# A change to a kernel

A Trainium2 kernel in Tile for eight cores. Each change is traced through the code before it is run; then its result is given, and at the end why.

## The inputs

From the reference program:

~~~python
kernel_name = 'mk_xattn_ffn_d1_seqx_r8_0a059a'
~~~

The reference program's inputs, by name, type and shape, before any split over the cores:

~~~text
x: bfloat16 [4, 256, 256]
ctx_1024: bfloat16 [4, 256, 128]
L0_xattn_in_proj_w: bfloat16 [256, 128]
L0_xattn_conv_w: bfloat16 [256, 4]
L0_xattn_conv_b: bfloat16 [256]
L0_xattn_x_proj_w: bfloat16 [40, 256]
L0_xattn_dt_proj_w: bfloat16 [256, 8]
L0_xattn_dt_proj_b: bfloat16 [256]
L0_xattn_A_log: bfloat16 [256, 16]
L0_xattn_D: bfloat16 [256]
L0_ffn_Wg: bfloat16 [256, 8]
L0_ffn_w1: bfloat16 [8, 256, 1024]
L0_ffn_w2: bfloat16 [8, 1024, 256]
~~~

## The kernel

This version passes the check below.

~~~python
from concourse import mybir
import concourse.bass as bass
ALU = mybir.AluOpType
ACT = mybir.ActivationFunctionType
ENG = mybir.EngineType
BF = mybir.dt.bfloat16
F32 = mybir.dt.float32
RG = [list(range(8))]
AX = mybir.AxisListType.X
def input_shard_spec():
    batch = ("core_b", "hbm")
    return {
        "x": (batch, None, None),
        "ctx_1024": (batch, None, None),
        "L0_xattn_dt_proj_w": ("core_a", None),
        "L0_xattn_dt_proj_b": ("core_a",),
        "L0_xattn_A_log": ("core_a", None),
        "L0_xattn_D": ("core_a",),
        "L0_ffn_w1": (("core_a", "core_b", "hbm"), None, None),
        "L0_ffn_w2": (("core_a", "core_b", "hbm"), None, None),
    }
NCH = 2
CAP = 320.0
EPS = 1e-5
CHUNKS = [(0, 64), (64, 64), (128, 64), (192, 64)]
WIDTHS = [128, 64, 32, 32]
GROUPS = [(s, t) for s in range(4) for t in (0, 8)]
def kernel(tc, ins, outs):
    nc = tc.nc
    with tc.sbuf_pool(name="sb", bufs=1) as sb, tc.sbuf_pool(name="wk", bufs=2) as wk, tc.psum_pool(name="ps", bufs=1) as ps, tc.tile_pool(name="dram", bufs=1, space=bass.MemoryType.DRAM) as dram:
        ev = [sb.tile([128, 2, 8, 64], BF, name="ev0"), sb.tile([128, 8, 2, 64], BF, name="ev1")]
        rl = [sb.tile([128, 8, n], F32, name=f"rl{c}") for c, n in enumerate((20, 10))]
        red = [sb.tile([128, 8, n], BF, name=f"red{i}") for i, n in enumerate(WIDTHS)]
        fin = [sb.tile([128, 8, n], BF, name=f"fin{i}") for i, n in enumerate(WIDTHS)]
        with tc.collective(replica_groups=RG, shared_outs=[t[:] for t in ev + rl + red + fin], sems=14) as cc:
            with tc.manual_schedule(engines={ENG.PE, ENG.DVE, ENG.Activation, ENG.Pool, ENG.SP}):
                body(tc, nc, ins, outs[0], sb, wk, ps, dram, cc, ev, rl, red, fin)
def body(tc, nc, ins, out, sb, wk, ps, dram, cc, ev, rl, red, fin):
    x, ctx = ins["x"], ins["ctx_1024"]
    V, S, T, P = nc.vector, nc.scalar, nc.tensor, nc.gpsimd
    ident = sb.tile([128, 128], BF, name="ident")
    ones = sb.tile([128, 256], BF, name="ones")
    V.memset(ones[:], 1.0)
    P.affine_select(out=ident[:], in_=ones[:, 0:128], compare_op=ALU.is_equal, fill=0.0, base=0, pattern=[[-1, 128]], channel_multiplier=1)
    x2w = [sb.tile([128, 3, 64], BF, name=f"x2w{s}") for s in range(2)]
    sqw = [sb.tile([128, 3, 64], BF, name=f"sqw{s}") for s in range(2)]
    x2b = sb.tile([128, 2, 64], BF, name="x2b")
    sqb = sb.tile([128, 2, 64], BF, name="sqb")
    x2 = [t[:, 1, :] for t in x2w] + [x2b[:, k, :] for k in range(2)]
    sq = [t[:, 1, :] for t in sqw] + [sqb[:, k, :] for k in range(2)]
    for s in range(2):
        V.memset(sqw[s][:, 0:3:2, :], 0.0)
    ctx_sb = sb.tile([128, 2, 128], BF, name="ctx_sb")
    nc.sync.dma_start(out=ctx_sb[:], in_=ctx[0].rearrange("(t p) d -> p t d", p=128))
    ip = sb.tile([128, 2, 128], BF, name="ip")
    nc.sync.dma_start(out=ip[:], in_=ins["L0_xattn_in_proj_w"].rearrange("(t p) d -> p t d", p=128))
    cw = sb.tile([128, 2, 4], BF, name="cw")
    nc.sync.dma_start(out=cw[:], in_=ins["L0_xattn_conv_w"].rearrange("(t p) k -> p t k", p=128))
    al = sb.tile([128, 16], BF, name="al")
    nc.sync.dma_start(out=al[:], in_=ins["L0_xattn_A_log"][:, :])
    xp = sb.tile([40, 256], BF, name="xp")
    nc.sync.dma_start(out=xp[:], in_=ins["L0_xattn_x_proj_w"][:, :])
    dtw = sb.tile([128, 8], BF, name="dtw")
    nc.sync.dma_start(out=dtw[:], in_=ins["L0_xattn_dt_proj_w"][:, :])
    cb = sb.tile([128, 2], BF, name="cb")
    nc.sync.dma_start(out=cb[:], in_=ins["L0_xattn_conv_b"].rearrange("(t p) -> p t", p=128))
    dtb = sb.tile([128, 1], BF, name="dtb")
    nc.sync.dma_start(out=dtb[:], in_=ins["L0_xattn_dt_proj_b"].rearrange("(p o) -> p o", o=1))
    dv = sb.tile([128, 1], BF, name="dv")
    nc.sync.dma_start(out=dv[:], in_=ins["L0_xattn_D"].rearrange("(p o) -> p o", o=1))
    xf = sb.tile([128, 2, 256], BF, name="xf")
    nc.sync.dma_start(out=xf[:], in_=x[0].rearrange("(t p) d -> p t d", p=128))
    w1 = sb.tile([128, 2, 1024], BF, name="w1")
    for q in range(2):
        nc.sync.dma_start(out=w1[:, :, q * 512:(q + 1) * 512], in_=ins["L0_ffn_w1"][0].rearrange("(t p) f -> p t f", p=128)[:, :, q * 512:(q + 1) * 512])
    wg = sb.tile([128, 2, 8], BF, name="wg")
    nc.sync.dma_start(out=wg[:], in_=ins["L0_ffn_Wg"].rearrange("(t p) k -> p t k", p=128))
    w2 = sb.tile([128, 8, 256], BF, name="w2")
    nc.sync.dma_start(out=w2[:], in_=ins["L0_ffn_w2"][0].rearrange("(t p) d -> p t d", p=128))
    S.preload_act_table_set("natural_log_exp_and_others")
    an = sb.tile([128, 16], BF, name="an")
    S.activation(an[:], al[:], ACT.Exp)
    S.preload_act_table_set("silu_and_others")
    def keep_busy(n):
        wps = ps.tile([128, 256], F32, name="wps", tag="out", bufs=2)
        for _ in range(n):
            T.matmul(wps[:], ones[:, 0:128], ones[:], start=True, stop=True)
    pidt = nc.tensor.partition_id()
    keep_busy(4)
    pid = nc.vector.partition_id()
    cwf = sb.tile([128, 8], F32, name="cwf")
    dg = sb.tile([128, 8, 128], BF, name="dg")
    cen = sb.tile([128, 128], BF, name="cen")
    V.memset(cen[:], 1.0 / 256)
    ncen = sb.tile([128, 128], BF, name="ncen")
    V.memset(ncen[:], -1.0 / 256)
    xin = sb.tile([128, 2, 4 + 256], BF, name="xin")
    V.memset(xin[:, :, 0:4], 0.0)
    wgx = sb.tile([128, 2, 9], BF, name="wgx")
    V.memset(wgx[:], 1.0 / 256)
    epsc = sb.tile([128, 2], F32, name="epsc")
    V.memset(epsc[:, 0:1], EPS)
    V.memset(epsc[:, 1:2], -0.5)
    onesf = sb.tile([128, 8], F32, name="onesf")
    V.memset(onesf[:], 1.0)
    zb = sb.tile([128, 9, 16], BF, name="zb")
    zc = zb[:, 0:8, 15]
    P.memset(zb[:], 0.0)
    P.affine_select(out=zc, in_=ones[:, 0:8], compare_op=ALU.is_ge, fill=0.0, base=0, pattern=[[-16, 8]], channel_multiplier=1)
    P.affine_select(out=zc, in_=zc, compare_op=ALU.is_ge, fill=0.0, base=15, pattern=[[16, 8]], channel_multiplier=-1)
    zf = zb[:].rearrange("p e t -> p (e t)")
    for s in range(2):
        P.memset(x2w[s][:, 0:3:2, :], 0.0)
    same, other, ust, ustf, upper = [sb.tile([128, 128], BF, name=n) for n in ("same", "other", "ust", "ustf", "upper")]
    xo = sb.tile([128, 2], BF, name="xo")
    yo = sb.tile([128, 4], BF, name="yo")
    P.memset(yo[:], 0.0)
    P.memset(xo[:], 0.0)
    P.memset(same[:], 0.0)
    for o in range(2):
        P.memset(same[64 * o:64 * o + 64, 64 * o:64 * o + 64], 1.0)
    P.tensor_tensor(other[:], ones[:, 0:128], same[:], op=ALU.subtract)
    P.affine_select(out=ust[:], in_=same[:], compare_op=ALU.is_gt, fill=0.0, base=0, pattern=[[1, 128]], channel_multiplier=-1)
    P.affine_select(out=ustf[:], in_=ones[:, 0:128], compare_op=ALU.is_gt, fill=0.0, base=0, pattern=[[1, 128]], channel_multiplier=-1)
    P.memset(upper[:, 0:64], 0.0)
    P.memset(upper[:, 64:128], 1.0)
    dA, db, hh = [], [], []
    for s, (_, w) in enumerate(CHUNKS):
        dA.append(sb.tile([128, 16, w + 2], F32, name=f"dA{s}"))
        db.append(sb.tile([128, 16, w + 2], BF, name=f"db{s}"))
        hh.append(sb.tile([128, 16, w + 2], BF, name=f"hh{s}"))
    sel = sb.tile([128, 128, 16], BF, name="sel")
    selA = sb.tile([128, 128, 16], BF, name="selA")
    idw = ident[:].rearrange("p (e t) -> p t e", t=16).unsqueeze(3).broadcast_to([128, 16, 8, 16])
    for q in range(2):
        r = slice(8 * q, 8 * q + 8)
        P.tensor_tensor(selA[:, 64 * q:64 * q + 64].rearrange("p (t e) n -> p t e n", e=8), idw[:, r], an[:].unsqueeze(1).unsqueeze(1).broadcast_to([128, 8, 8, 16]), op=ALU.mult)
    idc = sb.tile([128, 128], BF, name="idc")
    V.tensor_tensor(idc[:], ident[:], cen[:], op=ALU.subtract)
    eA, eB = [sb.tile([128, 4], BF, name=n) for n in ("eA", "eB")]
    P.memset(eA[:], 0.0)
    P.memset(eB[:], 0.0)
    V.tensor_copy(sel[:, 0:64].rearrange("p (t e) n -> p t e n", e=8), idw[:, 0:8])
    pt = ps.tile([128, 256], BF, name="pt", tag="pre", bufs=2)
    for t in range(2):
        T.transpose(pt[:, t * 128:(t + 1) * 128], ctx_sb[:, t, :], ident[:])
    cT = sb.tile([128, 256], BF, name="cT")
    V.tensor_copy(cT[:], pt[:])
    keep_busy(1)
    pip = ps.tile([128, 256], BF, name="pip", tag="pre", bufs=2)
    for t in range(2):
        T.transpose(pip[:, t * 128:(t + 1) * 128], ip[:, t, :], ident[:])
    V.tensor_copy(cwf[:], cw[:].rearrange("p t k -> p (t k)"))
    ipT = sb.tile([128, 256], BF, name="ipT")
    V.tensor_copy(ipT[:], pip[:])
    V.tensor_scalar(dg[:, 0, :], ident[:], cwf[:, 0:1], None, op0=ALU.mult)
    keep_busy(2)
    pxi = [ps.tile([128, 256], F32, name=f"pxi{t}", tag="bc", bufs=3) for t in range(2)]
    for t in range(2):
        T.matmul(pxi[t][:], ipT[:, t * 128:(t + 1) * 128], cT[:], start=True, stop=True)
    for i in range(1, 4):
        V.tensor_scalar(dg[:, i, :], ident[:], cwf[:, i:i + 1], None, op0=ALU.mult)
    V.tensor_copy(xin[:, 0, 4:132], pxi[0][:, 0:128])
    V.tensor_copy(xin[:, 0, 132:], pxi[0][:, 128:256])
    S.copy(xin[:, 1, 4:], pxi[1][:])
    for i in range(4, 8):
        V.tensor_scalar(dg[:, i, :], ident[:], cwf[:, i:i + 1], None, op0=ALU.mult)
    px = ps.tile([128, 2, 40], BF, name="px", tag="pre", bufs=2)
    for t in range(2):
        T.transpose(px[:, t, :], xp[:, t * 128:(t + 1) * 128], ident[0:40, 0:40])
    pd = ps.tile([8, 128], BF, name="pd", tag="pre", bufs=2)
    T.transpose(pd[:], dtw[:], ident[:])
    xr = sb.tile([128, 256], BF, name="xr")
    dd = sb.tile([128, 128], BF, name="dd")
    dvf = sb.tile([128, 1], F32, name="dvf")
    dtbf = sb.tile([128, 1], F32, name="dtbf")
    pu = [ps.tile([128, 256], F32, name=f"pu{t}", tag=("out", "y")[t], bufs=2 - t) for t in range(2)]
    u = sb.tile([128, 2, 256], BF, name="u")
    wdt = sb.tile([128, 2, 128], BF, name="wdt")
    xpr = sb.tile([128, 2, 2, 8, 16], BF, name="xpr")
    pdt = ps.tile([128, 2, 128], F32, name="pdt", tag="bc", bufs=3)
    for t in range(2):
        for l0, w in ((0, 128), (128, 128)) if t == 0 else ((0, 256),):
            for k in range(4):
                T.matmul(pu[t][:, l0:l0 + w], dg[:, t * 4 + k, :], xin[:, t, l0 + k + 1:l0 + k + 1 + w], start=(k == 0), stop=(k == 3))
        S.activation(u[:, t, :], pu[t][:], ACT.Silu, bias=cb[:, t:t + 1])
    dtT = sb.tile([8, 128], BF, name="dtT")
    V.tensor_copy(dtT[:], pd[:])
    V.tensor_copy(dtbf[:], dtb[:])
    for t in range(2):
        T.matmul(pdt[:, t, :], xp[0:8, t * 128:(t + 1) * 128], dtT[:], start=True, stop=True)
    S.preload_act_table_set("natural_log_exp_and_others")
    for t in range(2):
        V.tensor_copy(xpr[:, t], px[:, t, 8:40].rearrange("p (j n) -> p j n", j=2).unsqueeze(2).broadcast_to([128, 2, 8, 16]))
    V.tensor_copy(wdt[:], pdt[:])
    keep_busy(1)
    pxt = ps.tile([128, 256], BF, name="pxt", tag="pre", bufs=2)
    for t in range(2):
        T.transpose(pxt[:, t * 128:(t + 1) * 128], xf[:, t, bass.ds((pidt // 4) * 128, 128)], ident[:])
    xT = sb.tile([128, 256], BF, name="xT")
    pdl = ps.tile([128, 256], F32, name="pdl", tag="out", bufs=2)
    for t in range(2):
        T.matmul(pdl[:], wdt[:, t, :], u[:, t, :], start=(t == 0), stop=(t == 1))
    pbc = ps.tile([128, 2, 256], F32, name="pbc", tag="y", bufs=1)
    for j in range(2):
        for t in range(2):
            T.matmul(pbc[:, j, :], xpr[:, t, j].rearrange("p a n -> p (a n)"), u[:, t, :], start=(t == 0), stop=(t == 1))
    vb = sb.tile([128, 256], F32, name="vb")
    dl = sb.tile([128, 256], BF, name="dl")
    du = sb.tile([128, 256], BF, name="du")
    uo = sb.tile([128, 256], BF, name="uo")
    bc = sb.tile([128, 2, 256], BF, name="bc")
    parts = [slice(0, 64), slice(128, 256), slice(64, 128)]
    def half(c):
        return parts[c]
    def delta_s(c):
        S.activation(vb[:, half(c)], vb[:, half(c)], ACT.Exp)
        S.activation(vb[:, half(c)], vb[:, half(c)], ACT.Ln, bias=1.0)
    def delta_l(c):
        V.scalar_tensor_tensor(dl[:, half(c)], pdl[:, half(c)], dtbf[:], vb[:, half(c)], op0=ALU.add, op1=ALU.max)
    def delta_u(c):
        V.tensor_tensor(du[:, half(c)], dl[:, half(c)], uo[:, half(c)], op=ALU.mult)
    w1c = sb.tile([128, 2, 1024], BF, name="w1c")
    center_ev = []
    def center(t, q, tag="pre", bufs=2):
        pc = ps.tile([128, 512], F32, name="pc", tag=tag, bufs=bufs)
        T.matmul(pc[:], idc[:], w1[:, t, q * 512:(q + 1) * 512], start=True, stop=False)
        T.matmul(pc[:], ncen[:], w1[:, 1 - t, q * 512:(q + 1) * 512], start=False, stop=True)
        center_ev.append((w1c[:, t, q * 512:(q + 1) * 512], pc[:]))
    zr = sb.tile([128, 1], F32, name="zr")
    nzr = sb.tile([128, 1], F32, name="nzr")
    zm = sb.tile([128, 1], F32, name="zm")
    zn = sb.tile([128, 256], F32, name="zn")
    sz = sb.tile([128, 256], F32, name="sz")
    st = sb.tile([128, 6], F32, name="st")
    mv = sb.tile([128, 2], F32, name="mv")
    P.tensor_copy(sel[:, 64:128].rearrange("p (t e) n -> p t e n", e=8), idw[:, 8:16])
    for s in range(4):
        P.memset(dA[s][:, :, 0:2], 0.0)
        P.memset(db[s][:, :, 0:2], 0.0)
    V.tensor_copy(xT[:], pxt[:])
    V.tensor_copy(xr[:].unsqueeze(1), xf[:, bass.ds(pid // 4, 1), :])
    V.tensor_scalar(vb[:], pdl[:], dtbf[:], 30.0, op0=ALU.add, op1=ALU.min)
    delta_s(0)
    delta_s(2)
    V.tensor_copy(uo[:].unsqueeze(1), u[:, bass.ds(pid // 4, 1), :])
    V.bn_stats(st[:], xr[:])
    V.bn_aggr(mv[:], st[:])
    center(0, 0)
    S.copy(*center_ev.pop())
    center(1, 0)
    delta_l(0)
    V.tensor_copy(dvf[:], dv[:])
    delta_u(0)
    delta_l(2)
    V.tensor_copy(bc[:, 0, :], pbc[:, 0, :])
    pys, hcs, pdus, yms = {}, {}, {}, {}
    def gr(g):
        s, t0 = GROUPS[g]
        l0, w = CHUNKS[s]
        return s, t0, 8, l0, w
    def bc_dA(g):
        s, t0, nt, l0, w = gr(g)
        tag, bufs = ("out", 2) if g == 5 else ("bc", 3)
        pdb = ps.tile([128, nt, w], F32, name="pdb", tag=tag, bufs=bufs)
        for t in range(t0, t0 + nt):
            T.matmul(pdb[:, t - t0, :], selA[:, t * 8:(t + 1) * 8, :].rearrange("p e n -> p (e n)"), dl[:, l0:l0 + w], start=True, stop=True)
        return pdb
    def ex_dA(g, pdb):
        s, t0, nt, l0, w = gr(g)
        S.activation(dA[s][:, t0:t0 + nt, 2:], pdb[:], ACT.Exp, scale=-1.0)
    def bc_du(g):
        s, t0, nt, l0, w = gr(g)
        tag, bufs = ("out", 2) if g == 5 else ("bc", 3)
        pdu = ps.tile([128, nt, w], F32, name="pdu", tag=tag, bufs=bufs)
        for t in range(t0, t0 + nt):
            T.matmul(pdu[:, t - t0, :], sel[:, t * 8:(t + 1) * 8, :].rearrange("p e n -> p (e n)"), du[:, l0:l0 + w], start=True, stop=True)
        pdus[g] = pdu
    def ev_du(g):
        s, t0, nt, l0, w = gr(g)
        d = wk.tile([128, nt, w], BF, name="dub", bufs=3)
        S.copy(d[:], pdus[g][:])
        pdus[g] = d
    def bm(g, eng=V):
        s, t0, nt, l0, w = gr(g)
        eng.tensor_tensor(db[s][:, t0:t0 + nt, 2:], pdus[g][:] if g < 5 else pdus[g], bc[:, 0, l0:l0 + w].unsqueeze(1).broadcast_to([128, nt, w]), op=ALU.mult)
    def spread_du():
        dud = dram.tile([2, 128, 64], BF, name="dud")
        nc.sync.dma_start(out=dud[:].rearrange("c p l -> p c l"), in_=du[:, 128:256].rearrange("p (c l) -> p c l", c=2))
        for c, t0 in ((0, 8), (1, 0)):
            n = 16 - t0
            d = sb.tile([128, n, 64], BF, name=f"dus{c}")
            nc.sync.dma_start(out=d[:], in_=dud[c].rearrange("(e t) l -> e t l", t=16)[:, t0:16].unsqueeze(1).broadcast_to([8, 16, n, 64]))
            for k in range(n // 8):
                pdus[5 + c + k] = d[:, 8 * k:8 * k + 8]
    def scan(g):
        s, t0, nt, l0, w = gr(g)
        r = slice(t0, t0 + nt)
        V.tensor_tensor_scan(hh[s][:, r, :].rearrange("p t l -> p (t l)"), dA[s][:, r, :].rearrange("p t l -> p (t l)"), db[s][:, r, :].rearrange("p t l -> p (t l)"), 0.0, ALU.mult, ALU.add)
    def carry(g):
        s, t0, nt, _, _ = gr(g)
        wp = CHUNKS[s - 1][1] + 2
        P.tensor_copy(db[s][:, t0:t0 + nt, 1:2], hh[s - 1][:, t0:t0 + nt, wp - 1:wp])
    def cm(g, eng):
        s, t0, nt, l0, w = gr(g)
        hc = wk.tile([128, nt, w], BF, name="hc", bufs=4)
        eng.tensor_tensor(hc[:], hh[s][:, t0:t0 + nt, 2:], bc[:, 1, l0:l0 + w].unsqueeze(1).broadcast_to([128, nt, w]), op=ALU.mult)
        hcs[g] = hc
    def ysum(g):
        s, t0, nt, l0, w = gr(g)
        if t0 == 0:
            pys[s] = ps.tile([128, w], F32, name="py", tag="y", bufs=1)
            T.matmul(pys[s][:], dd[:], uo[:, l0:l0 + w], start=True, stop=False)
        for t in range(t0, t0 + nt):
            T.matmul(pys[s][:], zf[:, 15 - t:143 - t], hcs[g][:, t - t0, :], start=False, stop=(t == 15))
    every = [ev[0][:, s] for s in range(2)] + [ev[1][:, :, k] for k in range(2)]
    def finish_ym(s):
        l0, w = CHUNKS[s]
        ym = wk.tile([128, w], F32, name="ym")
        V.tensor_tensor(ym[:], pys[s][:], sz[:, l0:l0 + w], op=ALU.mult)
        yms[s] = ym
    def finish_x2(s, eng):
        l0, w = CHUNKS[s]
        xs = x2[s]
        eng.tensor_tensor(xs, yms[s][:], xT[:, l0:l0 + w], op=ALU.add)
        inc = cc.remote_dma_broadcast_einops(every[s], xs, remote_sem=cc.sems[s], repeat="R p f -> S p R f")
        cc.wait_inc(cc.sems[s], inc, acquire=[every[s]])
    hs = [sb.tile([128, 8, 256], BF, name=f"hs{s}") for s in range(2)]
    hsb = sb.tile([128, 8, 4, 128], BF, name="hsb")
    def rhs(s, t):
        return every[s][:, 4 * t:4 * t + 4]
    def relu(dst, src, eng):
        if eng == "A":
            S.activation(dst, src, ACT.Relu)
        else:
            V.tensor_scalar(dst, src, 0.0, None, op0=ALU.max)
    def up(s, fp, eng="A", tag="pre", mid=None):
        ph = ps.tile([128, 2, 4, 64], F32, name="ph", tag=tag, bufs={"pre": 2, "bc": 3}[tag])
        for j in range(2):
            f = 2 * fp + j
            for t in range(2):
                T.matmul(ph[:, j], w1c[:, t, f * 128:(f + 1) * 128], rhs(s, t), start=(t == 0), stop=(t == 1))
            if mid and j == 0:
                mid()
        if s < 2:
            dst = hs[s][:, 2 * fp:2 * fp + 2, :].rearrange("p f (b l) -> p f b l", b=4)
        else:
            dst = hsb[:, 2 * fp:2 * fp + 2, :, 64 * (s - 2):64 * (s - 1)]
        if eng:
            relu(dst, ph[:], eng)
        return dst, ph[:]
    def down(s, bp, po, f0=0, f1=8):
        for f in range(f0, f1):
            T.matmul(po, hs[s][:, f, 128 * bp:128 * bp + 128], w2[:, f, :], start=(f == 0), stop=(f == 7))
    mask = [sb.tile([128, 4, 1], BF, name=f"mask{c}") for c in range(2)]
    gall = sb.tile([128, 4, 1], F32, name="gall")
    pls = [sb.tile([128, n], F32, name=f"pls{c}") for c, n in enumerate((20, 10))]
    wgh = sb.tile([128, 9], BF, name="wgh")
    def plog(c):
        pl = ps.tile([128, 20 - 10 * c], F32, name="pl", tag="y", bufs=1)
        for k in range(2 - c):
            win = bass.ds(((pidt + 1) % 2) * 64, 128)
            xk, sk = [(w[k][:].rearrange("p a l -> p (a l)")[:, win] if c == 0 else b[:].rearrange("p a l -> p (a l)")) for w, b in ((x2w, x2b), (sqw, sqb))]
            T.matmul(pl[:, 10 * k:10 * k + 9], xk, wgh[:], start=True, stop=True)
            T.matmul(pl[:, 10 * k + 9:10 * k + 10], sk, cen[:, 0:1], start=True, stop=True)
        S.copy(pls[c][:], pl[:])
    def share(c):
        inc = cc.remote_dma_broadcast_einops(rl[c][:], pls[c][:], remote_sem=cc.sems[12 + c], repeat="R p f -> S p R f")
        cc.wait_inc(cc.sems[12 + c], inc, acquire=[rl[c][:]])
    rmk = [sb.tile([128, 4, 1], F32, name=f"rmk{c}") for c in range(2)]
    kept = sb.tile([128, 4, 1], F32, name="kept")
    mk = [mask[0][:], kept[:]]
    rt, mx, var, ex = [[sb.tile([128, 4, n], F32, name=f"{m}{c}") for c in range(2)] for m, n in (("rt", 10), ("mx", 8), ("var", 1), ("ex", 8))]
    rth = sb.tile([128, 2, 2, 20], F32, name="rth")
    def own(tile):
        return tile[:, :, bass.ds(pid, 1)]
    def total_logits(c):
        if c == 0:
            V.tensor_tensor(rth[:].rearrange("p b o n -> p (b o) n"), rl[0][:, 0:4, :], rl[0][:, 4:8, :], op=ALU.add)
            V.tensor_tensor(rt[0][:].rearrange("p (b k) n -> p b (k n)", b=2), rth[:, :, 0, :], rth[:, :, 1, :], op=ALU.add)
        else:
            V.tensor_tensor(rt[1][:], rl[1][:, 0:4, :], rl[1][:, 4:8, :], op=ALU.add)
    def top2(c):
        v = var[c]
        V.tensor_tensor(v[:], rt[c][:, :, 8:9], rt[c][:, :, 8:9], op=ALU.mult)
        V.max(mx[c][:, 0, :], rt[c][:, 0, 0:8])
        V.max(mx[c][:, 1, :], rt[c][:, 1, 0:8])
        V.tensor_tensor(v[:], rt[c][:, :, 9:10], v[:], op=ALU.subtract)
        V.max(mx[c][:, 2, :], rt[c][:, 2, 0:8])
        V.max(mx[c][:, 3, :], rt[c][:, 3, 0:8])
        V.tensor_scalar(v[:], v[:], 0.0, EPS, op0=ALU.max, op1=ALU.add)
        V.tensor_tensor(mask[c][:], own(rt[c]), mx[c][:, :, 1:2], op=ALU.is_ge)
        V.tensor_tensor(ex[c][:], rt[c][:, :, 0:8], mx[c][:, :, 0:1].broadcast_to([128, 4, 8]), op=ALU.subtract)
    def rstd_ffn(c, mid=None):
        S.activation(var[c][:], var[c][:], ACT.Ln)
        if mid:
            mid()
        S.activation(var[c][:], var[c][:], ACT.Exp, scale=-0.5)
    def softmax_in(c):
        V.tensor_tensor(ex[c][:], ex[c][:], var[c][:].broadcast_to([128, 4, 8]), op=ALU.mult)
        V.tensor_tensor(rmk[c][:], var[c][:], mk[c], op=ALU.mult)
    def softmax_exp(c):
        S.activation(ex[c][:], ex[c][:], ACT.Exp)
    def softmax_out(c, dst, mid=None):
        sm = wk.tile([128, 4, 1], F32, name="sm")
        V.tensor_reduce(sm[:], ex[c][:], AX, ALU.add)
        if mid:
            mid()
        V.tensor_tensor(rmk[c][:], own(ex[c]), rmk[c][:], op=ALU.mult)
        V.reciprocal(sm[:], sm[:])
        V.tensor_tensor(dst, rmk[c][:], sm[:], op=ALU.mult)
    gf = [sb.tile([128, 4, 1], F32, name=f"gf{c}") for c in range(2)]
    cumA, cumB = [sb.tile([128, 4], F32, name=n) for n in ("cumA", "cumB")]
    def countA():
        V.tensor_tensor_scan(cumA[:], onesf[:, 0:4], mask[0][:].rearrange("p b o -> p (b o)"), 0.0, ALU.mult, ALU.add)
        V.tensor_copy(eA[:, 1:4], cumA[:, 0:3])
        ends = cumA[:, 1:4:2]
        P.tensor_copy(xo[0:64, :], ends[0:64])
        P.tensor_copy(xo[64:128, 1:2], ends[64:128, 0:1])
        P.tensor_copy(yo[0:64, :].rearrange("p (a o) -> p a o", o=2), ends[0:64].unsqueeze(2).broadcast_to([64, 2, 2]))
        P.tensor_copy(yo[64:128, 1:3], ends[64:128, 0:1].broadcast_to([64, 2]))
        P.tensor_copy(yo[64:128, 3:4], ends[64:128, 1:2])
    def countB():
        V.tensor_tensor_scan(cumB[:], onesf[:, 0:4], mask[1][:].rearrange("p b o -> p (b o)"), 0.0, ALU.mult, ALU.add)
        V.tensor_copy(eB[:, 1:4], cumB[:, 0:3])
    def capacity():
        pp = ps.tile([128, 2, 4], F32, name="pp", tag="y", bufs=1)
        mA, mB = [mask[c][:].rearrange("p b o -> p (b o)") for c in range(2)]
        pairs = lambda t: t[:, 0:4:2].unsqueeze(2).broadcast_to([128, 2, 2])
        steps = [(ust[:], mA), (same[:], eA[:]), (other[:], xo[:].unsqueeze(2).broadcast_to([128, 2, 2])), (upper[:], pairs(mB)), (ones[:, 0:128], pairs(eB))], [(ones[:, 0:128], yo[:]), (ustf[:], mB), (ones[:, 0:128], eB[:])]
        for c in range(2):
            for k, (lhs, rhs_) in enumerate(steps[c]):
                T.matmul(pp[:, c, :], lhs, rhs_, start=(k == 0), stop=(k == len(steps[c]) - 1))
        return pp
    def keep(pp, c, dst, src):
        V.scalar_tensor_tensor(dst, pp[:, c, :].unsqueeze(2), CAP, src, op0=ALU.is_lt, op1=ALU.mult)
    b0 = bc_dA(0)
    ex_dA(0, b0)
    bc_du(0)
    b1 = bc_dA(1)
    ex_dA(1, b1)
    S.copy(bc[:, 1, :], pbc[:, 1, :])
    bm(0)
    delta_u(2)
    V.tensor_scalar(dd[:], ident[:], dvf[:], None, op0=ALU.mult)
    P.tensor_tensor(zr[:], mv[:, 1:2], epsc[:, 0:1], op=ALU.add)
    P.tensor_tensor(zr[:], zr[:], epsc[:, 1:2], op=ALU.pow)
    P.tensor_scalar(nzr[:], zr[:], -1.0, None, op0=ALU.mult)
    P.tensor_tensor(zm[:], mv[:, 0:1], zr[:], op=ALU.mult)
    P.tensor_scalar(zn[:], xr[:], mv[:, 0:1], zr[:], op0=ALU.subtract, op1=ALU.mult)
    scan(0)
    bc_du(1)
    ev_du(1)
    b2 = bc_dA(2)
    bc_du(2)
    ex_dA(2, b2)
    bm(1)
    S.activation(sz[:], xr[:], ACT.Exp, scale=nzr[:], bias=zm[:])
    S.activation(sz[:], sz[:], ACT.Ln, bias=1.0)
    S.activation(sz[:], sz[:], ACT.Exp, scale=-1.0)
    b3 = bc_dA(3)
    center(0, 1)
    ev_du(2)
    delta_s(1)
    keep_busy(3)
    bc_du(3)
    ev_du(3)
    S.copy(*center_ev.pop(0))
    S.copy(*center_ev.pop(0))
    ex_dA(3, b3)
    keep_busy(2)
    scan(1)
    cm(0, P)
    carry(2)
    P.tensor_tensor(sz[:], sz[:], zn[:], op=ALU.mult)
    carry(3)
    ysum(0)
    keep_busy(3)
    cm(1, V)
    bm(2)
    delta_l(1)
    ysum(1)
    bm(3, P)
    finish_ym(0)
    center(1, 1, "y", 1)
    delta_u(1)
    finish_x2(0, V)
    spread_du()
    pg = ps.tile([128, 2, 8], F32, name="pg", tag="pre", bufs=2)
    for t in range(2):
        T.matmul(pg[:, t, :], idc[:], wg[:, t, :], start=True, stop=False)
        T.matmul(pg[:, t, :], ncen[:], wg[:, 1 - t, :], start=False, stop=True)
    b4 = bc_dA(4)
    S.copy(wgx[:, :, 0:8], pg[:])
    S.copy(*center_ev.pop())
    ex_dA(4, b4)
    bc_du(4)
    ev_du(4)
    up(0, 0)
    b5 = bc_dA(5)
    scan(2)
    cm(2, P)
    scan(3)
    up(0, 1)
    ex_dA(5, b5)
    carry(4)
    ysum(2)
    carry(5)
    P.tensor_tensor(sq[0], x2[0], x2[0], op=ALU.mult)
    cm(3, V)
    ysum(3)
    up(0, 2, tag="bc")
    b6 = bc_dA(6)
    up(0, 3)
    ex_dA(6, b6)
    bm(4)
    scan(4)
    finish_ym(1)
    V.tensor_copy(wgh[:].unsqueeze(1), wgx[:, bass.ds(pid // 4, 1), :])
    finish_x2(1, V)
    cm(4, P)
    po = [ps.tile([128, 2, 256], F32, name=f"po{a}", tag="out", bufs=2) for a in range(2)]
    bm(5)
    bm(6)
    V.tensor_tensor(sq[1], x2[1], x2[1], op=ALU.mult)
    scan(5)
    carry(6)
    bm(7, P)
    b7 = bc_dA(7)
    ex_dA(7, b7)
    down(0, 0, po[0][:, 0])
    plog(0)
    share(0)
    down(0, 1, po[0][:, 1])
    carry(7)
    cm(5, P)
    scan(6)
    up(1, 0)
    ysum(4)
    up(1, 1, tag="bc")
    up(1, 2)
    ysum(5)
    scan(7)
    cm(6, P)
    finish_ym(2)
    finish_x2(2, P)
    P.tensor_tensor(sq[2], x2[2], x2[2], op=ALU.mult)
    up(1, 3, tag="bc")
    ysum(6)
    cm(7, V)
    ysum(7)
    down(1, 0, po[1][:, 0])
    total_logits(0)
    top2(0)
    rstd_ffn(0)
    finish_ym(3)
    finish_x2(3, V)
    V.tensor_tensor(sq[3], x2[3], x2[3], op=ALU.mult)
    plog(1)
    share(1)
    softmax_in(0)
    softmax_exp(0)
    countA()
    down(1, 1, po[1][:, 1])
    softmax_out(0, gall[:])
    up(2, 0)
    r21 = up(2, 1, "", tag="bc")
    total_logits(1)
    top2(1)
    rstd_ffn(1, mid=lambda: relu(*r21, "A"))
    countB()
    up(2, 2)
    cap = [capacity()]
    up(2, 3, tag="bc")
    late = up(3, 0, "")
    keep(cap[0], 0, gf[0][:], gall[:])
    keep(cap[0], 1, kept[:], mask[1][:])
    cs0 = sb.tile([128, 2, 2, 256], BF, name="cs0")
    cs1 = sb.tile([128, 4, 256], BF, name="cs1")
    NQ = 4
    pieces = [None, [0, 1], [2], [3]]
    def send(i):
        if i == 0:
            src = cs0[:].rearrange("p k b d -> p (k b d)")
        else:
            src = cs1[:, pieces[i][0]:pieces[i][-1] + 1, :].rearrange("p b d -> p (b d)")
        inc = cc.remote_dma_broadcast_einops(red[i][:], src.rearrange("p (s f) -> p s f", s=8), remote_sem=cc.sems[4 + i], rearrange="R p S f -> S p R f")
        cc.wait_inc(cc.sems[4 + i], inc, acquire=[red[i][:]])
    def residual(i):
        n = WIDTHS[i]
        tag, bufs = pf_tags[i]
        pf = ps.tile([128, n], F32, name="pf", tag=tag, bufs=bufs)
        if i == 0:
            slot, off = (pidt // 4) * 4 + (pidt % 2) * 2 + (pidt % 4) // 2, 0
        elif n == 64:
            slot, off = ((pidt % 4) // 2) * 4 + pidt // 4 + pieces[i][0], (pidt % 2) * 64
        else:
            slot, off = (pidt // 4) * 4 + pieces[i][0], (pidt % 4) * 32
        src = ev[1][:].rearrange("p r c l -> p r (c l)") if i else ev[0][:].rearrange("p k (r o) l -> p (k r) (o l)", o=2)
        T.matmul(pf[:], src[:, bass.ds(slot, 1), :].rearrange("p o l -> p (o l)"), ident[:] if i == 0 else ident[:, bass.ds(off, n)], start=True, stop=(i == 0))
        return pf
    def gather(i, fo):
        inc = cc.remote_dma_broadcast_einops(fin[i][:], fo[:], remote_sem=cc.sems[4 + NQ + i], repeat="R p f -> S p R f")
        cc.wait_inc(cc.sems[4 + NQ + i], inc, acquire=[fin[i][:]])
    def total(i):
        pf = residual(i)
        for r in range(8):
            T.matmul(pf[:], ident[:], red[i][:, r, :], start=False, stop=(r == 7))
        fo = sb.tile([128, WIDTHS[i]], BF, name=f"fo{i}")
        V.tensor_copy(fo[:], pf[:])
        gather(i, fo)
    pf_tags = [("y", 1), ("pre", 2), ("pre", 2), ("out", 2)]
    def down1(b, h0=0, h1=256):
        tag, bufs = (("out", 2), ("out", 2), ("bc", 3), ("bc", 3))[b]
        po = ps.tile([128, h1 - h0], F32, name="po1", tag=tag, bufs=bufs)
        for f in range(8):
            T.matmul(po[:], hsb[:, f, b, :], w2[:, f, h0:h1], start=(f == 0), stop=(f == 7))
        return po
    def gate(dst, src, g, eng):
        if eng == "A":
            S.activation(dst, src, ACT.Copy, scale=g)
        else:
            V.tensor_scalar(dst, src, g, None, op0=ALU.mult)
    def gate1(b, src, eng, h0=0, h1=256):
        gate(cs1[:, b, h0:h1], src, gf[1][:, b, :], eng)
    for k, eng in enumerate("AV"):
        for bp in range(2):
            gate(cs0[:, k, bp], po[k][:, bp], gf[0][:, 2 * bp + k, :], eng)
    send(0)
    softmax_in(1)
    relu(*late, "V")
    softmax_exp(1)
    up(3, 1, tag="bc")
    up(3, 2)
    up(3, 3, tag="bc")
    pf0 = residual(0)
    p0 = down1(0)
    softmax_out(1, gf[1][:])
    rs = sb.tile([128, 128], F32, name="rs")
    V.tensor_reduce(rs[:], red[0][:].rearrange("p r f -> p f r"), AX, ALU.add)
    fo0 = sb.tile([128, 128], BF, name="fo0")
    V.tensor_tensor(fo0[:], rs[:], pf0[:], op=ALU.add)
    gather(0, fo0)
    p1 = down1(1)
    gate1(0, p0[:], "A")
    gate1(1, p1[:], "A")
    send(1)
    p2 = down1(2)
    gate1(2, p2[:], "A")
    send(2)
    p3 = down1(3, 0, 192)
    gate1(3, p3[:], "A", 0, 192)
    p4 = down1(3, 192, 256)
    gate1(3, p4[:], "V", 192, 256)
    send(3)
    total(1)
    for s in range(2):
        for o in range(2):
            nc.sync.dma_start(out=out[o:4:2, 64 * s:64 * s + 64, :].rearrange("b l d -> l b d"), in_=fin[0][:].rearrange("p r f -> p (r f)")[64 * o:64 * o + 64, 512 * s:512 * s + 512].rearrange("p (b d) -> p b d", b=2))
    total(2)
    nc.sync.dma_start(out=out[0:2, 128:256, :].rearrange("b l d -> l b d"), in_=fin[1][:].rearrange("p r f -> p (r f)").rearrange("p (b d) -> p b d", d=256))
    total(3)
    nc.sync.dma_start(out=out[2, 128:256, :], in_=fin[2][:].rearrange("p r f -> p (r f)"))
    nc.sync.dma_start(out=out[3, 128:256, :], in_=fin[3][:].rearrange("p r f -> p (r f)"))
~~~

## The check

Each version is built for the chip and then run in the instruction-level simulator with its race detector on. The run must end, and the outputs must be finite and agree with the reference within bounds. A version can fail by a data race, a semaphore race, a deadlock, NaN or inf, wrong values, a read of memory that it has not written, or a refusal by the build. The simulator fills memory that was never written with NaN and refuses most reads of bytes that still belong to an earlier tile. Tile gives a tile its slot at its first write; tiles of one tag take their slots in the order in which the code first writes them, while other ready work may be reordered; a deadlock over slots is found when the kernel is built.

## Change 1, to the kernel above

~~~diff
--- before.py
+++ after.py
@@ -508,8 +508,8 @@
     carry(5)
     P.tensor_tensor(sq[0], x2[0], x2[0], op=ALU.mult)
     cm(3, V)
+    up(0, 2, tag="bc")
     ysum(3)
-    up(0, 2, tag="bc")
     b6 = bc_dA(6)
     up(0, 3)
     ex_dA(6, b6)
@@ -521,8 +521,8 @@
     cm(4, P)
     po = [ps.tile([128, 2, 256], F32, name=f"po{a}", tag="out", bufs=2) for a in range(2)]
     bm(5)
+    V.tensor_tensor(sq[1], x2[1], x2[1], op=ALU.mult)
     bm(6)
-    V.tensor_tensor(sq[1], x2[1], x2[1], op=ALU.mult)
     scan(5)
     carry(6)
     bm(7, P)
@@ -546,29 +546,30 @@
     finish_x2(2, P)
     P.tensor_tensor(sq[2], x2[2], x2[2], op=ALU.mult)
     up(1, 3, tag="bc")
+    down(1, 0, po[1][:, 0], 0, 2)
     ysum(6)
     cm(7, V)
     ysum(7)
-    down(1, 0, po[1][:, 0])
-    total_logits(0)
-    top2(0)
-    rstd_ffn(0)
+    down(1, 0, po[1][:, 0], 2, 8)
     finish_ym(3)
     finish_x2(3, V)
     V.tensor_tensor(sq[3], x2[3], x2[3], op=ALU.mult)
     plog(1)
     share(1)
+    total_logits(0)
+    top2(0)
+    rstd_ffn(0)
+    countA()
     softmax_in(0)
     softmax_exp(0)
-    countA()
     down(1, 1, po[1][:, 1])
-    softmax_out(0, gall[:])
     up(2, 0)
     r21 = up(2, 1, "", tag="bc")
     total_logits(1)
     top2(1)
     rstd_ffn(1, mid=lambda: relu(*r21, "A"))
     countB()
+    softmax_out(0, gall[:])
     up(2, 2)
     cap = [capacity()]
     up(2, 3, tag="bc")
@@ -632,10 +633,11 @@
     softmax_exp(1)
     up(3, 1, tag="bc")
     up(3, 2)
-    up(3, 3, tag="bc")
+    r33 = up(3, 3, "", tag="bc")
     pf0 = residual(0)
     p0 = down1(0)
     softmax_out(1, gf[1][:])
+    relu(*r33, "V")
     rs = sb.tile([128, 128], F32, name="rs")
     V.tensor_reduce(rs[:], red[0][:].rearrange("p r f -> p f r"), AX, ALU.add)
     fo0 = sb.tile([128, 128], BF, name="fo0")
~~~

### Trace

1. Hunks in order.
 a. `up(0, 2, tag="bc")` moves ahead of `ysum(3)`: tags "bc" and "y", `hs[0]`.
 b. The `sq[1]` product moves ahead of `bm(6)` on Vector.
 c. `down(1, 0, po[1][:, 0])` splits into f 0..1 and f 2..7 around `ysum(6)`, `cm(7, V)`, `ysum(7)`.
 d. `total_logits(0)`, `top2(0)`, `rstd_ffn(0)` move after `share(1)`, with `countA()` next, ahead of `softmax_in(0)`.
 e. `softmax_out(0, gall[:])` moves after `countB()`.
 f. `up(3, 3, tag="bc")` becomes `r33 = up(3, 3, "", tag="bc")`; its relu is issued after `down1(0)` and `softmax_out(1, ...)`, on Vector: touches `hsb`, a "bc" bank.

2. Hunk a: does the earlier `up(0, 2)` wait for a slot freed only later? The preceding "bc" tiles are pdb for g=4 and pdu for g=4; `ex_dA(4, b4)` and `ev_du(4)` free them on Scalar, both issued earlier (g=5 uses "out"). `ysum(3)` adds into `pys[1]` in the "y" bank, with `start=False`, and `up` writes another bank, so the open group there keeps its written-bits. No cycle.

3. Hunk b: `sq[1]` reads `x2[1]`, written on Vector by `finish_x2(1, V)` several lines above. Its reader `plog(0)` comes later still. Nothing turns on this swap.

4. Hunk c: does the first piece read unwritten `hs[1]`, or lose its partial sum? For f=0,1 it reads `hs[1][:, 0:2]`, whose writer is the relu in `up(1, 0)`, issued before. `start=(f == 0)` falls in the first piece, `stop=(f == 7)` in the second. Between them PE writes only `pys[3]`, tag "y". `po[1]` is 2*256*4 = 2048 bytes, one whole bank, and `down(1, 1, ...)`, which starts a group in that same bank, remains after f=7. The Trainium skill's PSUM page says a first_mm clears bits over the whole bank; no such matmul falls between the pieces. The "out" slot it takes was freed by earlier Scalar reads such as `ex_dA(5, b5)`. The sum survives.

5. Hunk d: can `plog(1)` now wait on something behind it? Its "y" tile needs `finish_ym(3)` to have read `pys[3]`; that Vector instruction is now reached sooner, with no wait on `rl[0]` in front. `pls[1]` is a separate tile from `pls[0]`. `total_logits(0)` needs `rl[0]`, sent by `share(0)` long before. `countA()` reads `mask[0]`, whose writer is the `is_ge` in `top2(0)`, still directly before. `eA`, `xo` and `yo` are filled before `capacity()`. The order holds.

6. Hunk e: `softmax_out(0)` reads `ex[0]` and `rmk[0]`. The calls for c=1 in between write `ex[1]`, `var[1]`, `rt[1]`, `mx[1]`, which are separate tiles. `gall` is first read in `keep(cap[0], 0, gf[0][:], gall[:])`, below the new place. `sm` has two slots in `wk`. That closes on those lines.

7. Hunk f: who writes `hsb` for f=6,7 before `p0 = down1(0)` reads it? `up(s, fp)` with s=3, fp=3 sets `dst = hsb[:, 6:8, :, 64:128]`; `if eng:` is false for `""`, so only the PSUM tile `ph` is written. `up(2, 3)` wrote `hsb[:, 6:8, :, 0:64]` only. `down1(0)` runs f=0..7 with stationary operand `hsb[:, f, b, :]`, all 128 columns:
 - f=0: columns 0..63 from `up(2, 0)`, 64..127 from `relu(*late, "V")`, issued earlier.
 - f=3: `up(2, 1)` via `relu(*r21, "A")`, and `up(3, 1)`.
 - f=6,7: columns 64..127 have no earlier writer. `relu(*r33, "V")` stands two calls below.

8. Could a dependency make PE wait for that relu anyway? Dependencies follow the order in which accesses are traced: the read in `down1(0)` comes first, so the relu write is ordered after it as write-after-read. `hsb` is a single tile in `sb` with `bufs=1`, with no loop or earlier fill of these columns. The read therefore meets unwritten bytes on every schedule.

9. What does the late relu do afterwards? `down1(1)` onwards follow it in trace order and get good data. Vector's wait on PE's `down1(0)` is no cycle: PE there needs an "out" slot, held by `po[0]`/`po[1]` and freed by the four `gate` calls before `send(0)`, and the `hsb` columns whose relus are issued earlier. The "bc" bank of `r33` is freed before the later "bc" needs of `down1(2)` and `down1(3)`. So no race or deadlock precedes the bad read.

10. Weighing: hunks a to e close; hunk f is certain. The build should finish, and the simulator should reach `down1(0)` at f=6, reading `hsb[:, 6, 0, 64:128]` before anything has written it. The bytes are NaN-filled; the forecast is a read of never-written memory.

Verdict before the run: it reads memory that it has not written, or goes out of bounds (chance of passing: 2 in 100).

### Result

The version read memory that it had not written, or went out of bounds.

~~~text
concourse.bass_interp.WorkerFailure: Worker process crashed during simulation: 1 (exit code 1), 2 (exit code 1), 3 (exit code 1), 4 (exit code 1), 5 (exit code 1), 6 (exit code 1), 7 (exit code 1), 8 (exit code 1)
Worker 1 raised RuntimeError: Attempt to read data for sbuf tensor hsb_364 (id: 99) accessed memory that's partially uninitialized
(The other workers' errors are in this exception's `raised`, and on stderr.)
~~~

## Trying a fix

Step 7 found this fault. The message's `hsb` read is `down1(0)` meeting unwritten columns 64..127 at f=6,7, and its "partially" fits the filled columns 0..63. The repair must put `relu(*r33, "V")` ahead of `p0 = down1(0)`, keeping it deferred and on Vector.

~~~diff
--- before.py
+++ after.py
@@ -636,7 +636,7 @@
     r33 = up(3, 3, "", tag="bc")
     pf0 = residual(0)
+    relu(*r33, "V")
     p0 = down1(0)
     softmax_out(1, gf[1][:])
-    relu(*r33, "V")
     rs = sb.tile([128, 128], F32, name="rs")
     V.tensor_reduce(rs[:], red[0][:].rearrange("p r f -> p f r"), AX, ALU.add)
~~~

All eight f blocks of `hsb` are now written before `down1(0)` in traced order, so PE waits for Vector's relu. Vector reaches it after `softmax_in(1)` and the `late` relu, and needs only `up(3, 3)`, which PE issues earlier, so no cycle appears. The relu frees its "bc" bank before `down1(2)`. Hunks a to e show no second fault on recounting; a hidden one is the remaining risk. Chance of passing: 95 in 100.

The patched version passed the check.

The run bears out the cause: with the relu ahead of `down1(0)`, the read finds written columns and the check ends in a pass; it was not run on a chip. The patch cures the fault by giving the read the order that it needs. It gives up running `down1(0)` before the relu, and `softmax_out(1, gf[1][:])` now follows that relu on Vector. Hunks a to e passed only together, so none is proven alone.

## Why change 1 failed

Tile takes dependencies from the order in which the code writes the accesses. A write that comes later in that order becomes a write after the read and cannot feed it.

Before change 1, `up(3, 3, tag="bc")` used the default `eng="A"`, so the relu stood inside the call, ahead of `down1(0)`.

A chip would be harmed too (not run): the matmul would take whatever SBUF held there, and rows 64..127 of `p0`, gated by `gate1(0, p0[:], "A")`, would be wrong.

The trace in hindsight. Step 7 decided the case by listing the writers against the full 128-column read, and step 8 rightly closed the hope that a dependency would make the matmul wait. Two details are inexact. Step 5 puts the `is_ge` of `top2(0)` "still directly before" `countA()`: the `ex[0]` subtraction and `rstd_ffn(0)` stand between them, and before the change more calls did; none of these writes `mask[0]`, so the closing holds. Step 4's "no such matmul" holds for the bank of `po[1]`: `ysum(6)` does start a group between the two pieces, in the "y" bank.

The patched version keeps hunks a to e unchanged, so its pass agrees with the closings in steps 2 to 6 as far as the simulator shows. The slice f=6 in step 10 stays an inference, because the message names the tile and not the slice. No step leaned on left-out lines.

To carry over. When a change turns a fused evacuation into a deferred one (here `eng=""` plus a later `relu`), list every consumer of the destination and check that the deferred write stands before the first of them in program order, slice by slice.
